# A crossbar DMA transpose between two new SBUF buffers, added to the sync engine's load stream

A Trainium2 kernel in raw Bass, reviewed for correctness before it was run.

## The reference

~~~python
import numpy as np
import jax
import jax.numpy as jnp
def _softmax(x, axis=-1):
    return jax.nn.softmax(x, axis=axis)
def _gelu(x):
    return jax.nn.gelu(x, approximate=True)
def _silu(x):
    return jax.nn.silu(x)
def _sigmoid(x):
    return jax.nn.sigmoid(x)
def _layernorm(x, axis=-1, eps=1e-05):
    m = jnp.mean(x, axis=axis, keepdims=True)
    v = jnp.var(x, axis=axis, keepdims=True)
    return (x - m) / jnp.sqrt(v + eps)
def _scatter_add(tgt, idx, src, axis=0):
    return tgt.at[idx].add(src)
def _segment_sum(src, seg, n):
    return jax.ops.segment_sum(src, seg, n)
kernel_name = 'mk_dlrm_tower_d1_rec_r8_a5f555'
def setup_inputs(seed: int=0):
    np.random.seed(seed)
    _w = jnp.asarray
    def _rec_inputs():
        import jax
        import jax.numpy as jnp
        _tk = jax.random.key(seed)
        dense_ctx = jax.random.normal(jax.random.fold_in(_tk, 190), (2048, 16), jnp.float32)
        ids = jnp.stack([jax.random.randint(jax.random.fold_in(_tk, 200 + f), (2048,), 0, v, jnp.int32) for f, v in enumerate([1000, 125000, 1250, 12500, 12500, 1250, 1000, 1000, 12500, 12500, 125000, 12500, 125000, 12500, 1250, 1000, 1250, 1250, 12500, 1000, 12500, 1000, 1000, 1000, 1000, 1000, 1250, 1250, 1000, 1000, 1000, 1000])], axis=1)
        tbl_0 = 0.05 * jax.random.normal(jax.random.fold_in(_tk, 500 + 0), (1000, 64), jnp.float32)
        tbl_1 = 0.05 * jax.random.normal(jax.random.fold_in(_tk, 500 + 1), (125000, 64), jnp.float32)
        tbl_2 = 0.05 * jax.random.normal(jax.random.fold_in(_tk, 500 + 2), (1250, 64), jnp.float32)
        tbl_3 = 0.05 * jax.random.normal(jax.random.fold_in(_tk, 500 + 3), (12500, 64), jnp.float32)
        tbl_4 = 0.05 * jax.random.normal(jax.random.fold_in(_tk, 500 + 4), (12500, 64), jnp.float32)
        tbl_5 = 0.05 * jax.random.normal(jax.random.fold_in(_tk, 500 + 5), (1250, 64), jnp.float32)
        tbl_6 = 0.05 * jax.random.normal(jax.random.fold_in(_tk, 500 + 6), (1000, 64), jnp.float32)
        tbl_7 = 0.05 * jax.random.normal(jax.random.fold_in(_tk, 500 + 7), (1000, 64), jnp.float32)
        tbl_8 = 0.05 * jax.random.normal(jax.random.fold_in(_tk, 500 + 8), (12500, 64), jnp.float32)
        tbl_9 = 0.05 * jax.random.normal(jax.random.fold_in(_tk, 500 + 9), (12500, 64), jnp.float32)
        tbl_10 = 0.05 * jax.random.normal(jax.random.fold_in(_tk, 500 + 10), (125000, 64), jnp.float32)
        tbl_11 = 0.05 * jax.random.normal(jax.random.fold_in(_tk, 500 + 11), (12500, 64), jnp.float32)
        tbl_12 = 0.05 * jax.random.normal(jax.random.fold_in(_tk, 500 + 12), (125000, 64), jnp.float32)
        tbl_13 = 0.05 * jax.random.normal(jax.random.fold_in(_tk, 500 + 13), (12500, 64), jnp.float32)
        tbl_14 = 0.05 * jax.random.normal(jax.random.fold_in(_tk, 500 + 14), (1250, 64), jnp.float32)
        tbl_15 = 0.05 * jax.random.normal(jax.random.fold_in(_tk, 500 + 15), (1000, 64), jnp.float32)
        tbl_16 = 0.05 * jax.random.normal(jax.random.fold_in(_tk, 500 + 16), (1250, 64), jnp.float32)
        tbl_17 = 0.05 * jax.random.normal(jax.random.fold_in(_tk, 500 + 17), (1250, 64), jnp.float32)
        tbl_18 = 0.05 * jax.random.normal(jax.random.fold_in(_tk, 500 + 18), (12500, 64), jnp.float32)
        tbl_19 = 0.05 * jax.random.normal(jax.random.fold_in(_tk, 500 + 19), (1000, 64), jnp.float32)
        tbl_20 = 0.05 * jax.random.normal(jax.random.fold_in(_tk, 500 + 20), (12500, 64), jnp.float32)
        tbl_21 = 0.05 * jax.random.normal(jax.random.fold_in(_tk, 500 + 21), (1000, 64), jnp.float32)
        tbl_22 = 0.05 * jax.random.normal(jax.random.fold_in(_tk, 500 + 22), (1000, 64), jnp.float32)
        tbl_23 = 0.05 * jax.random.normal(jax.random.fold_in(_tk, 500 + 23), (1000, 64), jnp.float32)
        tbl_24 = 0.05 * jax.random.normal(jax.random.fold_in(_tk, 500 + 24), (1000, 64), jnp.float32)
        tbl_25 = 0.05 * jax.random.normal(jax.random.fold_in(_tk, 500 + 25), (1000, 64), jnp.float32)
        tbl_26 = 0.05 * jax.random.normal(jax.random.fold_in(_tk, 500 + 26), (1250, 64), jnp.float32)
        tbl_27 = 0.05 * jax.random.normal(jax.random.fold_in(_tk, 500 + 27), (1250, 64), jnp.float32)
        tbl_28 = 0.05 * jax.random.normal(jax.random.fold_in(_tk, 500 + 28), (1000, 64), jnp.float32)
        tbl_29 = 0.05 * jax.random.normal(jax.random.fold_in(_tk, 500 + 29), (1000, 64), jnp.float32)
        tbl_30 = 0.05 * jax.random.normal(jax.random.fold_in(_tk, 500 + 30), (1000, 64), jnp.float32)
        tbl_31 = 0.05 * jax.random.normal(jax.random.fold_in(_tk, 500 + 31), (1000, 64), jnp.float32)
        _rk = jax.random.fold_in(_tk, 7)
        W_top1 = 0.0428746 * jax.random.normal(jax.random.fold_in(_tk, 801), (544, 512), jnp.float32)
        W_top2 = 0.0441942 * jax.random.normal(jax.random.fold_in(_tk, 802), (512, 256), jnp.float32)
        W_top3 = 0.0625 * jax.random.normal(jax.random.fold_in(_tk, 803), (256, 1), jnp.float32)
        b_top1 = jnp.zeros((512,), jnp.float32)
        b_top2 = jnp.zeros((256,), jnp.float32)
        return (dense_ctx, ids, tbl_0, tbl_1, tbl_2, tbl_3, tbl_4, tbl_5, tbl_6, tbl_7, tbl_8, tbl_9, tbl_10, tbl_11, tbl_12, tbl_13, tbl_14, tbl_15, tbl_16, tbl_17, tbl_18, tbl_19, tbl_20, tbl_21, tbl_22, tbl_23, tbl_24, tbl_25, tbl_26, tbl_27, tbl_28, tbl_29, tbl_30, tbl_31, W_top1, b_top1, W_top2, b_top2, W_top3)
    dense_ctx, ids, tbl_0, tbl_1, tbl_2, tbl_3, tbl_4, tbl_5, tbl_6, tbl_7, tbl_8, tbl_9, tbl_10, tbl_11, tbl_12, tbl_13, tbl_14, tbl_15, tbl_16, tbl_17, tbl_18, tbl_19, tbl_20, tbl_21, tbl_22, tbl_23, tbl_24, tbl_25, tbl_26, tbl_27, tbl_28, tbl_29, tbl_30, tbl_31, W_top1, b_top1, W_top2, b_top2, W_top3 = _rec_inputs()
    def _L0_rec_setup():
        import jax, jax.numpy as jnp
        import numpy as np
        B, F, D = (512, 32, 64)
        II, JJ = np.triu_indices(F, k=1)
        P = II.shape[0]
        key = jax.random.key(seed)
        kx, kk = jax.random.split(key)
        x = jax.random.normal(kx, (B, F, D), dtype=jnp.float32)
        kernels = jax.random.normal(kk, (P, D, D), dtype=jnp.float32) * 0.001
        return {'x': x, 'kernels': kernels}
    _L0_rec_all = _L0_rec_setup()
    _L0_rec_in = {k: v for k, v in _L0_rec_all.items() if k in ('kernels',)}
    del _L0_rec_all
    return {'dense_ctx': dense_ctx, 'ids': ids, 'tbl_0': tbl_0, 'tbl_1': tbl_1, 'tbl_2': tbl_2, 'tbl_3': tbl_3, 'tbl_4': tbl_4, 'tbl_5': tbl_5, 'tbl_6': tbl_6, 'tbl_7': tbl_7, 'tbl_8': tbl_8, 'tbl_9': tbl_9, 'tbl_10': tbl_10, 'tbl_11': tbl_11, 'tbl_12': tbl_12, 'tbl_13': tbl_13, 'tbl_14': tbl_14, 'tbl_15': tbl_15, 'tbl_16': tbl_16, 'tbl_17': tbl_17, 'tbl_18': tbl_18, 'tbl_19': tbl_19, 'tbl_20': tbl_20, 'tbl_21': tbl_21, 'tbl_22': tbl_22, 'tbl_23': tbl_23, 'tbl_24': tbl_24, 'tbl_25': tbl_25, 'tbl_26': tbl_26, 'tbl_27': tbl_27, 'tbl_28': tbl_28, 'tbl_29': tbl_29, 'tbl_30': tbl_30, 'tbl_31': tbl_31, 'W_top1': W_top1, 'b_top1': b_top1, 'W_top2': W_top2, 'b_top2': b_top2, 'W_top3': W_top3, 'L0_rec_kernels': _L0_rec_in['kernels']}
def reference(dense_ctx, ids, tbl_0, tbl_1, tbl_2, tbl_3, tbl_4, tbl_5, tbl_6, tbl_7, tbl_8, tbl_9, tbl_10, tbl_11, tbl_12, tbl_13, tbl_14, tbl_15, tbl_16, tbl_17, tbl_18, tbl_19, tbl_20, tbl_21, tbl_22, tbl_23, tbl_24, tbl_25, tbl_26, tbl_27, tbl_28, tbl_29, tbl_30, tbl_31, W_top1, b_top1, W_top2, b_top2, W_top3, L0_rec_kernels):
    import jax
    import jax.numpy as jnp
    def _L0_rec_ref(x, kernels):
        import jax, jax.numpy as jnp
        import numpy as np
        B, F, D = (512, 32, 64)
        II, JJ = np.triu_indices(F, k=1)
        P = II.shape[0]
        z = jnp.sum(x, axis=-1)
        xi = x[:, II, :]
        xj = x[:, JJ, :]
        outer = jnp.einsum('bpd,pde,bpe->bp', xi, kernels, xj)
        return jnp.concatenate([z, outer], axis=1)
    e = jnp.stack([tbl_0[ids[:, 0]], tbl_1[ids[:, 1]], tbl_2[ids[:, 2]], tbl_3[ids[:, 3]], tbl_4[ids[:, 4]], tbl_5[ids[:, 5]], tbl_6[ids[:, 6]], tbl_7[ids[:, 7]], tbl_8[ids[:, 8]], tbl_9[ids[:, 9]], tbl_10[ids[:, 10]], tbl_11[ids[:, 11]], tbl_12[ids[:, 12]], tbl_13[ids[:, 13]], tbl_14[ids[:, 14]], tbl_15[ids[:, 15]], tbl_16[ids[:, 16]], tbl_17[ids[:, 17]], tbl_18[ids[:, 18]], tbl_19[ids[:, 19]], tbl_20[ids[:, 20]], tbl_21[ids[:, 21]], tbl_22[ids[:, 22]], tbl_23[ids[:, 23]], tbl_24[ids[:, 24]], tbl_25[ids[:, 25]], tbl_26[ids[:, 26]], tbl_27[ids[:, 27]], tbl_28[ids[:, 28]], tbl_29[ids[:, 29]], tbl_30[ids[:, 30]], tbl_31[ids[:, 31]]], axis=1)
    z = _L0_rec_ref(e, L0_rec_kernels)
    z = z.reshape(z.shape[0], -1)
    h = jnp.concatenate([z, dense_ctx], axis=1)
    h = jnp.maximum(h @ W_top1 + b_top1, 0.0)
    h = jnp.maximum(h @ W_top2 + b_top2, 0.0)
    y = h @ W_top3
    return y
_drawn_inputs = setup_inputs
def setup_inputs(seed=0):
    import zlib
    import numpy as np
    out = dict(_drawn_inputs(seed))
    spreads = {'b_top1': (0.0, 0.1), 'b_top2': (0.0, 0.1)}
    factors = {'L0_rec_kernels': 64.0}
    for name, (base, spread) in spreads.items():
        noise = np.random.default_rng([zlib.crc32(name.encode()), seed]).standard_normal(out[name].shape)
        drawn = base * np.exp(spread * noise) if base else spread * noise
        out[name] = jnp.asarray(drawn.astype(out[name].dtype))
    for name, factor in factors.items():
        out[name] = (out[name] * factor).astype(out[name].dtype)
    return out
~~~

## The kernel before

This version passed the check below.

~~~python
import concourse.bass as bass
from concourse import mybir
from contextlib import ExitStack
P = 128
BATCH, FIELDS, DIM = 2048, 32, 64
DENSE = 16
N1, N2 = 512, 256
COUPLES = FIELDS // 2
TILE = 512
WIDTHS = [256, 256, 512, 512, 512]
TILES = len(WIDTHS)
GATHER_SLOTS = 8
XT_SLOTS = 20
FIRST_EXTRA = XT_SLOTS
EXTRAS = 4
Y_SLOTS = 3
GROUP_SLOTS = [4] * TILES
PROD_SLOTS = 8
SPLIT_WIDTH = 256
SETS = COUPLES // 4
QUADRANTS = 4
STRIPS = 32
J1, J2 = N1 // P, N2 // P
K_CHUNKS = [2, 4, 8, 8, 8, 8, 8, 8, 8, 8, 8, 8, 8, 8, 8, 8, 6]
def steps_of_tile():
    steps = []
    for k in range(COUPLES):
        if k == COUPLES - 1:
            steps += [("inner", SETS - 1, n) for n in range(3)]
        steps += [("pair", k, m) for m in range(k - k % 2)]
        if k % 4 == 0 and k:
            steps += [("inner", k // 4 - 1, n) for n in range(3)]
    return steps
def inner_units(s, n):
    a, b, c, d, e, f, g, h = range(8 * s, 8 * s + 8)
    return [((a, (c, d)), (h, (e, f))),
            ((c, (b, d)), (f, (e, g))),
            ((g, (e, h)), (b, (a, d)))][n]
def units_of(step):
    kind, k, m = step
    if kind == "pair":
        return (2 * k, (2 * m, 2 * m + 1)), (2 * k + 1, (2 * m, 2 * m + 1))
    return inner_units(k, m)
STEPS = steps_of_tile()
N_STEPS = len(STEPS)
UNITS = 2 * N_STEPS
CHUNK_STEPS = 2 * STRIPS
CHUNKS = -(-N_STEPS // CHUNK_STEPS)
PAIRS = FIELDS * (FIELDS - 1) // 2
assert sum(WIDTHS) == BATCH and 4 * UNITS // 2 >= PAIRS and sum(K_CHUNKS) == N_STEPS
def step_at(*step):
    return STEPS.index(step)
def k_chunk(d):
    c = 0
    while d >= sum(K_CHUNKS[:c + 1]):
        c += 1
    return c
def pack(t):
    return TILE // WIDTHS[t]
def step_columns(t):
    return 32 if WIDTHS[t] >= SPLIT_WIDTH else P
def groups(t):
    size = GROUP_SLOTS[t] * pack(t)
    return list(range(0, N_STEPS, size)) + [N_STEPS]
def group_number(t, d):
    return sum(len(groups(before)) - 1 for before in range(t)) + d // (GROUP_SLOTS[t] * pack(t))
def ends_chunk(t, g):
    end = groups(t)[g + 1]
    return end == N_STEPS or end % CHUNK_STEPS == 0
assert all(P % pack(t) == 0 and N_STEPS % pack(t) == 0 and CHUNK_STEPS % (GROUP_SLOTS[t] * pack(t)) == 0
           for t in range(TILES))
def unit_place(u):
    r = u % (QUADRANTS * STRIPS)
    return r % QUADRANTS, r // QUADRANTS
def last_step_of_couple(k):
    out = 0
    for d, (kind, a, b) in enumerate(STEPS):
        if kind == "pair" and k in (a, b) or kind == "inner" and a == k // 4:
            out = d
    return out
def first_step_of_couple(k):
    return min(d for d, (kind, a, _) in enumerate(STEPS) if kind == "pair" and a >= k)
def rowsets(t):
    return WIDTHS[t] // P
def first_block(t):
    return sum(WIDTHS[:t]) // P
AHEAD = 6
PAIR_STEPS = [8, 20, 36, 56, 72, 84, 100, 116]
MLP_STEPS = (0, 8, 16, 24)
def first_tile_work():
    work = {d: [] for d in range(N_STEPS)}
    p = pack(0)
    for k in range(COUPLES):
        d = first_step_of_couple(k)
        d = d if k <= 8 else d - 3 if k < COUPLES - 1 else step_at("inner", SETS - 1, 0) - 9
        work[d // p * p].append(("couple", 0, k))
    for s, d in enumerate((first_step_of_couple(4), step_at("inner", 1, 0) - 6, step_at("inner", 2, 0) - 8,
                           step_at("inner", SETS - 1, 0) - 7)):
        work[d // p * p].append(("extra", 0, s))
    for j in range(0, AHEAD, 2):
        work[N_STEPS - 2 * (AHEAD - j)].append(("couples", 1, j))
    work[N_STEPS - 2 * AHEAD - 4].append(("fields", 0, 0))
    return work
def later_tile_work(t):
    work = {d: [] for d in range(N_STEPS)}
    p = pack(t)
    for j, d in enumerate(PAIR_STEPS):
        n = COUPLES * t + AHEAD + 2 * j
        if n < COUPLES * TILES:
            work[d // p * p].append(("couples", *divmod(n, COUPLES)))
        if AHEAD + 2 * j == COUPLES - 2:
            work[d // p * p + 4].append(("fields", t, 0))
    for d, what in zip(MLP_STEPS, (("mlp1", t - 1, 0), ("mlp1", t - 1, 1), ("mlp2", t - 1, 0), ("mlp3", t - 1, 0))):
        work[groups(t)[1] + d].append(what)
    work[0].append(("extra", t, 0))
    for s in range(1, SETS):
        work[(step_at("inner", s - 1, 2) + 10) // p * p].append(("extra", t, s))
    return work
def plan(t):
    work = first_tile_work() if t == 0 else later_tile_work(t)
    order = []
    for d in range(N_STEPS):
        order += work[d]
        order.append(("step", t, d))
        if d + 1 in groups(t):
            g = groups(t).index(d + 1) - 1
            if g > 0:
                order.append(("sum", t, g - 1))
            elif t > 0:
                order.append(("sum", t - 1, len(groups(t - 1)) - 2))
    if t == TILES - 1:
        order.append(("sum", t, len(groups(t)) - 2))
        order += [("mlp1", t, 0), ("mlp1", t, 1), ("mlp2", t, 0), ("mlp3", t, 0)]
    return order
PLAN = [what for t in range(TILES) for what in plan(t)]
Y_ORDER = [what for what in PLAN if what[0] not in ("sum", "extra") and (what[0] != "step" or what[2] % pack(what[1]) == 0)]
Y_USES = {what: u for u, what in enumerate(Y_ORDER)}
def runs_of(t):
    runs, d = [], 0
    while d < N_STEPS:
        (kind, k, m), n = STEPS[d], 1
        if d % pack(t) < pack(t) - 1 and kind == "pair" and STEPS[d + 1] == ("pair", k, m + 1):
            n = 1 + (slot_of(t, m + 1) == slot_of(t, m) + 1)
        runs.append((d, n))
        d += n
    return runs
def y_use(kind, t, n):
    return Y_USES[(kind, t, n // pack(t) * pack(t) if kind == "step" else n)]
def copy_use(t, k):
    for what in [("couple", t, k)] + [("couples", t, k), ("couples", t, k - 1)]:
        if what in Y_USES:
            return Y_USES[what]
def act_uses_through(u):
    return sum(what[0] != "step" for what in Y_ORDER[:u + 1])
def copied(t, k):
    return act_uses_through(copy_use(t, k))
GATHER_LEAD = 56
STEPS_BEFORE = {}
_steps = 0
for _what in PLAN:
    STEPS_BEFORE[_what] = _steps
    _steps += _what[0] == "step"
FULL_STEPS = [0]
for _t in range(TILES):
    for _d in range(N_STEPS):
        FULL_STEPS.append(FULL_STEPS[-1] + WIDTHS[_t] / TILE)
def steps_before_gather(t, k, i):
    what = Y_ORDER[copy_use(t, k)]
    goal = FULL_STEPS[STEPS_BEFORE[what]] - GATHER_LEAD + i + 2 * rowsets(t) * (k - what[2])
    return sum(done <= goal for done in FULL_STEPS) - 1 if goal > 0 else 0
def slot_of(t, k):
    return (COUPLES * t + k) % XT_SLOTS
def slots_of(t, step):
    kind, k, m = step
    if kind == "pair":
        return slot_of(t, m), slot_of(t, m)
    return [(slot_of(t, 4 * k + 1), slot_of(t, 4 * k + 2)),
            (FIRST_EXTRA, FIRST_EXTRA + 2), (FIRST_EXTRA + 1, FIRST_EXTRA + 3)][m]
def tower_program(nc, dense, ids, tables, pair_k, w1, w1z, b1, w2, b2, w3, out):
    f32, i32 = mybir.dt.float32, mybir.dt.int32
    ACT = mybir.ActivationFunctionType
    ALU = mybir.AluOpType
    with ExitStack() as ctx:
        def sb(name, shape, dt=f32):
            return ctx.enter_context(nc.sbuf_tensor(name, shape, dt))
        def bank(name, shape):
            return ctx.enter_context(nc.psum_tensor(name, shape, f32))
        def sem(name):
            return ctx.enter_context(nc.semaphore(name))
        kw = sb("kw", [P, N_STEPS, P])
        xt = sb("xt", [P, XT_SLOTS + EXTRAS, TILE])
        prod = sb("prod", [P, PROD_SLOTS, 2 * TILE])
        rows = sb("rows", [P, GATHER_SLOTS, TILE // P, 2, DIM])
        h_in = sb("h_in", [P, CHUNKS, 2, TILE])
        z_rows = sb("z_rows", [P, TILE // P, 2, DIM])
        z_in = sb("z_in", [P, TILE])
        h1 = sb("h1", [P, J1, TILE])
        h2 = sb("h2", [P, J2, TILE])
        w1_sb = sb("w1_sb", [P, CHUNKS, 2, N1])
        w1z_sb = sb("w1z_sb", [P, N1])
        w2_sb = sb("w2_sb", [P, J1, N2])
        w3_sb = sb("w3_sb", [P, J2])
        b1_sb = sb("b1_sb", [P, J1])
        b2_sb = sb("b2_sb", [P, J2])
        ids_sb = sb("ids_sb", [P, BATCH // P, FIELDS], i32)
        ident = sb("ident", [P, P])
        ones_strip = sb("ones_strip", [P, 63])
        y_banks = [bank(f"y{i}", [P, 2, TILE]) for i in range(Y_SLOTS)]
        accs = bank("accs", [P, 2, TILE])
        first_ids_loaded = sem("first_ids_loaded")
        ids_loaded = sem("ids_loaded")
        ident_zeroed = sem("ident_zeroed")
        strip_zeroed = sem("strip_zeroed")
        consts_made = sem("consts_made")
        z_rows_zeroed = sem("z_rows_zeroed")
        k_loaded = [sem(f"k_loaded{c}") for c in range(len(K_CHUNKS))]
        gathered = [sem(f"gathered{s}") for s in range(GATHER_SLOTS)]
        extra_made = sem("extra_made")
        y_full = sem("y_full")
        y_read = sem("y_read")
        act_read = sem("act_read")
        half_read = sem("half_read")
        summed = sem("summed")
        acc_read = sem("acc_read")
        fields_summed = sem("fields_summed")
        fields_doubled = sem("fields_doubled")
        dense_loaded = sem("dense_loaded")
        small_loaded = sem("small_loaded")
        weights_loaded = sem("weights_loaded")
        out_stored = sem("out_stored")
        block = ctx.enter_context(nc.Block())
        def y_part(t, d, n=1):
            u, w, i = y_use("step", t, d), WIDTHS[t], d % pack(t)
            y = y_banks[u % Y_SLOTS][:, :, i * w:(i + n) * w]
            return y if n == 1 else y.rearrange("p h (s b) -> p s h b", s=n)
        def prod_part(t, d, n=1):
            w, i = WIDTHS[t], d % (GROUP_SLOTS[t] * pack(t))
            slot = PROD_SLOTS // 2 * (group_number(t, d) % 2) + i // pack(t)
            first = i % pack(t) * 2 * w
            part = prod[:, slot, first:first + 2 * n * w]
            return part.rearrange("p (h b) -> p h b", h=2) if n == 1 else part.rearrange("p (s h b) -> p s h b", s=n, h=2)
        def couple(t, k):
            return COUPLES * t + k
        def rows_in(n):
            return sum(16 * 2 * rowsets(m // COUPLES) for m in range(n % GATHER_SLOTS, n + 1, GATHER_SLOTS))
        @block.gpsimd
        def _(pool):
            pool.memset(ident[:], 0.0).then_inc(ident_zeroed, 1)
            pool.wait_ge(ident_zeroed, 1)
            pool.affine_select(out=ident[:], in_=ident[:], compare_op=ALU.not_equal, fill=1.0, base=0,
                               pattern=[[-1, P]], channel_multiplier=1).then_inc(consts_made, 1)
            pool.wait_ge(first_ids_loaded, 16)
            for t in range(TILES):
                if t == 1:
                    pool.wait_ge(ids_loaded, 16)
                for k in range(COUPLES):
                    n = couple(t, k)
                    s = n % GATHER_SLOTS
                    if n >= GATHER_SLOTS:
                        pool.wait_ge(y_full, copy_use(*divmod(n - GATHER_SLOTS, COUPLES)) + 1)
                        pool.wait_ge(fields_summed, n - GATHER_SLOTS + 1)
                    for h in range(2):
                        for c in range(rowsets(t)):
                            f = 2 * k + h
                            b = first_block(t) + c
                            steps = steps_before_gather(t, k, rowsets(t) * h + c) if t > 0 else 0
                            if steps > 0:
                                pool.wait_ge(y_read, steps)
                            pool.indirect_dma_start(
                                out=rows[:, s, c, h, :], out_offset=None, in_=tables[f],
                                in_offset=bass.IndirectOffsetOnAxis(ap=ids_sb[:, b, f:f + 1], axis=0)
                            ).then_inc(gathered[s], 16)
            for s in range(GATHER_SLOTS):
                pool.wait_ge(gathered[s], rows_in(COUPLES * TILES - GATHER_SLOTS + s))
        @block.sync
        def _(sp):
            sp.dma_start(ids_sb[:, 0:rowsets(0), :], ids[:, 0:rowsets(0), :]).then_inc(first_ids_loaded, 16)
            sp.dma_start(ids_sb[:, rowsets(0):, :], ids[:, rowsets(0):, :]).then_inc(ids_loaded, 16)
            first = 0
            for c, n in enumerate(K_CHUNKS):
                sp.dma_start(kw[:, first:first + n, :],
                             pair_k[:, first * P:(first + n) * P].rearrange("p (k e) -> p k e", e=P)
                             ).then_inc(k_loaded[c], 16)
                first += n
            sp.dma_start(b1_sb[:], b1).then_inc(small_loaded, 16)
            sp.dma_start(b2_sb[:], b2).then_inc(small_loaded, 16)
            sp.dma_start(w3_sb[:], w3).then_inc(small_loaded, 16)
            sp.dma_start(w1_sb[:], w1).then_inc(weights_loaded, 16)
            sp.dma_start(w1z_sb[:], w1z).then_inc(weights_loaded, 16)
            sp.dma_start(w2_sb[:], w2).then_inc(weights_loaded, 16)
            sp.wait_ge(z_rows_zeroed, 1)
            for t in range(TILES):
                if t > 0:
                    sp.wait_ge(y_full, y_use("fields", t - 1, 0) + 1)
                for half in range(2):
                    sp.dma_start(z_rows[:, 0:rowsets(t), half, FIELDS:FIELDS + DENSE],
                                 dense[:, first_block(t):first_block(t) + rowsets(t), :]).then_inc(dense_loaded, 16)
        @block.scalar
        def _(act):
            def copy_couples(t, k, count):
                u = copy_use(t, k)
                w = WIDTHS[t]
                act.wait_ge(y_full, u + 1)
                if couple(t, k) >= XT_SLOTS:
                    before, kb = divmod(couple(t, k) + count - 1 - XT_SLOTS, COUPLES)
                    act.wait_ge(y_read, N_STEPS * before + last_step_of_couple(kb) + 1)
                s = slot_of(t, k)
                nc.scalar.copy(xt[:, s:s + count, 0:w], y_banks[u % Y_SLOTS][:, 0:count, 0:w]).then_inc(act_read, 1)
            def make_extra(t, s):
                b, d, e = [slot_of(t, 4 * s + n) for n in range(3)]
                g = slot_of(t, 4 * s + 3)
                act.wait_ge(act_read, copied(t, 4 * s + 3))
                if s > 0:
                    act.wait_ge(y_read, N_STEPS * t + step_at("inner", s - 1, 2) + 1)
                elif t > 0:
                    act.wait_ge(y_read, N_STEPS * (t - 1) + step_at("inner", SETS - 1, 2) + 1)
                x0, x1, x2, x3 = range(FIRST_EXTRA, FIRST_EXTRA + EXTRAS)
                w = WIDTHS[t]
                nc.scalar.copy(xt[0:DIM, x0, 0:w], xt[DIM:P, b, 0:w]).then_inc(extra_made, 1)
                nc.scalar.copy(xt[0:DIM, x3, 0:w], xt[0:DIM, b, 0:w]).then_inc(extra_made, 1)
                nc.scalar.copy(xt[DIM:P, x0:x3 + 1:3, 0:w], xt[DIM:P, d:d + 1, 0:w].to_broadcast([DIM, 2, w])
                               ).then_inc(extra_made, 1)
                nc.scalar.copy(xt[0:DIM, x1:x2 + 1, 0:w], xt[0:DIM, e:e + 1, 0:w].to_broadcast([DIM, 2, w])
                               ).then_inc(extra_made, 1)
                nc.scalar.copy(xt[DIM:P, x2, 0:w], xt[0:DIM, g, 0:w]).then_inc(extra_made, 1)
                nc.scalar.copy(xt[DIM:P, x1, 0:w], xt[DIM:P, g, 0:w]).then_inc(extra_made, 1)
            def read_acc(t, c):
                act.wait_ge(summed, group_number(t, min(CHUNK_STEPS * (c + 1), N_STEPS) - 1) + 1)
                if t > 0:
                    act.wait_ge(y_full, y_use("mlp1", t - 1, 1) + 1)
                w = WIDTHS[t]
                nc.scalar.copy(h_in[:, c, :, 0:w], accs[:, :, 0:w]).then_inc(acc_read, 1)
            def read_fields(t):
                u = y_use("fields", t, 0)
                w = WIDTHS[t]
                act.wait_ge(y_full, u + 1)
                nc.scalar.copy(z_in[:, 0:w], y_banks[u % Y_SLOTS][:, 0, 0:w]).then_inc(act_read, 1)
            def read_mlp1(t, pair):
                u = y_use("mlp1", t, pair)
                w = WIDTHS[t]
                if t == 0 and pair == 0:
                    act.wait_ge(small_loaded, 48)
                elif pair == 0:
                    act.wait_ge(y_full, y_use("mlp2", t - 1, 0) + 1)
                    act.wait_ge(out_stored, 16 * t)
                act.wait_ge(y_full, u + 1)
                for h, done in enumerate((half_read, act_read)):
                    j = 2 * pair + h
                    nc.scalar.activation(h1[:, j, 0:w], y_banks[u % Y_SLOTS][:, h, 0:w], ACT.Relu,
                                         bias=b1_sb[:, j:j + 1]).then_inc(done, 1)
            def read_mlp2(t):
                u = y_use("mlp2", t, 0)
                w = WIDTHS[t]
                if t > 0:
                    act.wait_ge(y_full, y_use("mlp3", t - 1, 0) + 1)
                act.wait_ge(y_full, u + 1)
                for j, done in enumerate((half_read, act_read)):
                    nc.scalar.activation(h2[:, j, 0:w], y_banks[u % Y_SLOTS][:, j, 0:w], ACT.Relu,
                                         bias=b2_sb[:, j:j + 1]).then_inc(done, 1)
            def read_mlp3(t):
                u = y_use("mlp3", t, 0)
                w = WIDTHS[t]
                act.wait_ge(y_full, u + 1)
                nc.scalar.copy(h1[0:1, 0, 0:w], y_banks[u % Y_SLOTS][0:1, 0, 0:w]).then_inc(act_read, 1)
                act.wait_ge(act_read, act_uses_through(u))
                act.dma_start(out[0:1, P * first_block(t):P * first_block(t) + w], h1[0:1, 0, 0:w]
                              ).then_inc(out_stored, 16)
            for what, t, n in PLAN:
                if what == "couple":
                    copy_couples(t, n, 1)
                elif what == "couples":
                    copy_couples(t, n, 2)
                elif what == "extra":
                    make_extra(t, n)
                elif what == "sum" and ends_chunk(t, n):
                    read_acc(t, groups(t)[n] // CHUNK_STEPS)
                elif what == "fields":
                    read_fields(t)
                elif what == "mlp1":
                    read_mlp1(t, n)
                elif what == "mlp2":
                    read_mlp2(t)
                elif what == "mlp3":
                    read_mlp3(t)
            act.wait_ge(out_stored, 16 * TILES)
        @block.vector
        def _(dve):
            dve.memset(ones_strip[:], 0.0).then_inc(strip_zeroed, 1)
            dve.memset(z_rows[:], 0.0).then_inc(z_rows_zeroed, 1)
            dve.wait_ge(strip_zeroed, 1)
            dve.memset(ones_strip[:, STRIPS - 1:STRIPS], 1.0).then_inc(consts_made, 1)
            dve.wait_ge(z_rows_zeroed, 1)
            def field_sums(t, k):
                n = couple(t, k)
                dve.wait_ge(gathered[n % GATHER_SLOTS], rows_in(n))
                if k == 0 and t > 0:
                    dve.wait_ge(y_full, y_use("fields", t - 1, 0) + 1)
                nc.vector.reduce_sum(z_rows[:, 0:rowsets(t), 0, 2 * k:2 * k + 2],
                                     rows[:, n % GATHER_SLOTS, 0:rowsets(t), :, :], axis=mybir.AxisListType.X
                                     ).then_inc(fields_summed, 1)
                if k == COUPLES - 1:
                    dve.wait_ge(fields_summed, n + 1)
                    nc.vector.tensor_copy(z_rows[:, 0:rowsets(t), 1, 0:FIELDS], z_rows[:, 0:rowsets(t), 0, 0:FIELDS]
                                          ).then_inc(fields_doubled, 1)
            def multiply(t, d, n):
                g = group_number(t, d)
                w = WIDTHS[t]
                if d % pack(t) == 0:
                    dve.wait_ge(y_full, y_use("step", t, d) + 1)
                if g >= 2 and d in groups(t):
                    dve.wait_ge(summed, g - 1)
                if STEPS[d][0] == "inner" and STEPS[d][2] > 0:
                    dve.wait_ge(extra_made, 6 * (SETS * t + STEPS[d][1] + 1))
                m0, m1 = slots_of(t, STEPS[d])
                if n == 2:
                    x = xt[:, m0:m0 + 2, 0:w].rearrange("p s (h b) -> p s h b", h=1).to_broadcast([P, 2, 2, w])
                elif m0 == m1:
                    x = xt[:, m0:m0 + 1, 0:w].to_broadcast([P, 2, w])
                elif m0 < m1:
                    x = xt[:, m0:m1 + 1:m1 - m0, 0:w]
                nc.vector.tensor_tensor(prod_part(t, d, n), y_part(t, d, n), x, ALU.mult).then_inc(y_read, n)
            runs = [dict(runs_of(t)) for t in range(TILES)]
            for what, t, n in PLAN:
                if what == "couple":
                    field_sums(t, n)
                elif what == "couples":
                    for k in range(n, n + 2):
                        field_sums(t, k)
                elif what == "step" and n in runs[t]:
                    multiply(t, n, runs[t][n])
        @block.tensor
        def _(pe):
            def take_y(u):
                if u >= Y_SLOTS:
                    kind, t, d = Y_ORDER[u - Y_SLOTS]
                    if kind == "step":
                        pe.wait_ge(y_read, N_STEPS * t + d + pack(t))
                    else:
                        pe.wait_ge(act_read, act_uses_through(u - Y_SLOTS))
                return y_banks[u % Y_SLOTS]
            def transpose_couples(t, k, count):
                y = None
                for h in range(count):
                    n = couple(t, k + h)
                    s = n % GATHER_SLOTS
                    pe.wait_ge(gathered[s], rows_in(n))
                    if h == 0:
                        y = take_y(copy_use(t, k))
                    for c in range(rowsets(t)):
                        last = nc.tensor.transpose(y[:, h, P * c:P * c + P],
                                                   rows[:, s, c, :, :].rearrange("p h d -> p (h d)"), ident[:])
                last.then_inc(y_full, 1)
            def do_step(t, d):
                units = units_of(STEPS[d])
                pe.wait_ge(act_read, copied(t, max(units[0][0], units[1][0]) // 2))
                if t == 0 and (d == 0 or k_chunk(d) != k_chunk(d - 1)):
                    pe.wait_ge(k_loaded[k_chunk(d)], 16)
                if d % pack(t) == 0:
                    take_y(y_use("step", t, d))
                y = y_part(t, d)
                w = WIDTHS[t]
                size = step_columns(t)
                for first in range(0, P, size):
                    columns = slice(first, first + size)
                    for h in range(2):
                        part = slice(DIM * h, DIM * h + DIM)
                        last = nc.tensor.matmul(y[columns, h, :], kw[part, d, columns],
                                                xt[part, slot_of(t, units[h][0] // 2), 0:w], start=True, stop=True)
                if d % pack(t) == pack(t) - 1:
                    last.then_inc(y_full, 1)
            def sum_group(t, g):
                first, end = groups(t)[g:g + 2]
                c = CHUNKS * t + first // CHUNK_STEPS
                w = WIDTHS[t]
                if first % CHUNK_STEPS == 0 and c >= 1:
                    pe.wait_ge(acc_read, c)
                pe.wait_ge(y_read, N_STEPS * t + end)
                for u in range(2 * first, 2 * end):
                    q, s = unit_place(u)
                    for n in range(2):
                        part = slice(DIM * n, DIM * n + DIM)
                        last = nc.tensor.matmul(accs[32 * q:32 * q + 32, n, 0:w],
                                                ones_strip[part, STRIPS - 1 - s:2 * STRIPS - 1 - s],
                                                prod_part(t, u // 2)[part, u % 2, :], start=s == 0,
                                                stop=ends_chunk(t, g) and u >= 2 * end - QUADRANTS)
                last.then_inc(summed, 1)
            def transpose_fields(t):
                pe.wait_ge(fields_doubled, t + 1)
                pe.wait_ge(dense_loaded, 32 * (t + 1))
                y = take_y(y_use("fields", t, 0))
                for c in range(rowsets(t)):
                    last = nc.tensor.transpose(y[:, 0, P * c:P * c + P],
                                               z_rows[:, c, :, :].rearrange("p h d -> p (h d)"), ident[:])
                last.then_inc(y_full, 1)
            def mlp1(t, pair):
                if pair == 0:
                    if t == 0:
                        pe.wait_ge(weights_loaded, 48)
                    pe.wait_ge(act_read, act_uses_through(y_use("fields", t, 0)))
                    pe.wait_ge(acc_read, CHUNKS * (t + 1) - 1)
                w = WIDTHS[t]
                y = take_y(y_use("mlp1", t, pair))
                for h in range(2):
                    j = 2 * pair + h
                    for c in range(CHUNKS - 1):
                        for n in range(2):
                            nc.tensor.matmul(y[:, h, 0:w], w1_sb[:, c, n, j * P:(j + 1) * P], h_in[:, c, n, 0:w],
                                             start=c == 0 and n == 0, stop=False)
                for h in range(2):
                    part = slice(DIM * h, DIM * h + DIM)
                    j = 2 * pair + h
                    nc.tensor.matmul(y[:, h, 0:w], w1z_sb[part, j * P:(j + 1) * P], z_in[part, 0:w],
                                     start=False, stop=False)
                pe.wait_ge(acc_read, CHUNKS * (t + 1))
                for h in range(2):
                    j = 2 * pair + h
                    for n in range(2):
                        last = nc.tensor.matmul(y[:, h, 0:w], w1_sb[:, CHUNKS - 1, n, j * P:(j + 1) * P],
                                                h_in[:, CHUNKS - 1, n, 0:w], start=False, stop=n == 1)
                last.then_inc(y_full, 1)
            def mlp2(t):
                u = y_use("mlp2", t, 0)
                w = WIDTHS[t]
                for c in range(J1):
                    if c % 2 == 0:
                        pe.wait_ge(half_read, 3 * t + c // 2 + 1)
                    else:
                        pe.wait_ge(act_read, act_uses_through(y_use("mlp1", t, c // 2)))
                    if c == 0:
                        y = take_y(u)
                    for j in range(J2):
                        last = nc.tensor.matmul(y[:, j, 0:w], w2_sb[:, c, j * P:(j + 1) * P], h1[:, c, 0:w],
                                                start=c == 0, stop=c == J1 - 1)
                last.then_inc(y_full, 1)
            def mlp3(t):
                pe.wait_ge(half_read, 3 * t + 3)
                y = take_y(y_use("mlp3", t, 0))
                w = WIDTHS[t]
                for c in range(J2):
                    if c == J2 - 1:
                        pe.wait_ge(act_read, act_uses_through(y_use("mlp2", t, 0)))
                    last = nc.tensor.matmul(y[0:1, 0, 0:w], w3_sb[:, c:c + 1], h2[:, c, 0:w],
                                            start=c == 0, stop=c == J2 - 1)
                last.then_inc(y_full, 1)
            pe.wait_ge(consts_made, 2)
            for what, t, n in PLAN:
                if what == "couple":
                    transpose_couples(t, n, 1)
                elif what == "couples":
                    transpose_couples(t, n, 2)
                elif what == "step":
                    do_step(t, n)
                elif what == "sum":
                    sum_group(t, n)
                elif what == "fields":
                    transpose_fields(t)
                elif what == "mlp1":
                    mlp1(t, n)
                elif what == "mlp2":
                    mlp2(t)
                elif what == "mlp3":
                    mlp3(t)
def kernel(**inputs):
    import numpy as np
    import concourse.bacc as bacc
    from concourse.bass_utils import run_bass_kernel_spmd
    f32 = mybir.dt.float32
    nc = bacc.Bacc("TRN2", target_bir_lowering=False, num_devices=1)
    arrays = {}
    def dram_in(name, a):
        a = np.ascontiguousarray(a)
        arrays[name] = a
        return nc.dram_tensor(name, a.shape, mybir.dt.from_np(a.dtype), kind="ExternalInput").ap()
    ids = np.asarray(inputs["ids"]).reshape(BATCH // P, P, FIELDS).transpose(1, 0, 2)
    dense = np.asarray(inputs["dense_ctx"]).reshape(BATCH // P, P, DENSE).transpose(1, 0, 2)
    index = {}
    for i in range(FIELDS):
        for j in range(i + 1, FIELDS):
            index[(i, j)] = len(index)
    pair_k = np.asarray(inputs["L0_rec_kernels"])
    w_top1 = np.asarray(inputs["W_top1"])
    k = np.zeros((P, N_STEPS, P), pair_k.dtype)
    w1 = np.zeros((CHUNKS, 2, P, N1), w_top1.dtype)
    for d, step in enumerate(STEPS):
        for h, (i, targets) in enumerate(units_of(step)):
            u = 2 * d + h
            q, s = unit_place(u)
            for n, f in enumerate(targets):
                pair = index[(min(i, f), max(i, f))]
                k[DIM * h:DIM * h + DIM, d, DIM * n:DIM * n + DIM] = pair_k[pair] if i < f else pair_k[pair].T
                w1[u // (QUADRANTS * STRIPS), n, 32 * q + s] = w_top1[FIELDS + pair]
    w1z = np.zeros((P, N1), w_top1.dtype)
    for half in (0, DIM):
        w1z[half:half + FIELDS] = w_top1[:FIELDS]
        w1z[half + FIELDS:half + FIELDS + DENSE] = w_top1[FIELDS + PAIRS:]
    args = [
        dram_in("dense", dense),
        dram_in("ids", ids),
        [dram_in(f"tbl_{f}", np.asarray(inputs[f"tbl_{f}"])) for f in range(FIELDS)],
        dram_in("pair_k", k.reshape(P, N_STEPS * P)),
        dram_in("w1", w1.transpose(2, 0, 1, 3)),
        dram_in("w1z", w1z),
        dram_in("b1", np.asarray(inputs["b_top1"]).reshape(J1, P).T),
        dram_in("w2", np.asarray(inputs["W_top2"]).reshape(J1, P, N2).transpose(1, 0, 2)),
        dram_in("b2", np.asarray(inputs["b_top2"]).reshape(J2, P).T),
        dram_in("w3", np.asarray(inputs["W_top3"]).reshape(J2, P).T),
        nc.dram_tensor("out", (1, BATCH), f32, kind="ExternalOutput").ap(),
    ]
    tower_program(nc, *args)
    r = run_bass_kernel_spmd(nc, [arrays], core_ids=[0])
    return r.results[0]["out"].reshape(BATCH, 1)
~~~

## The change

The change puts one hardware DMA transpose on the sync queue, after the weight loads and before the dense-context loads. A new uint16 buffer `src` is zeroed by the vector engine and transposed into a second buffer `tr` as four 128x128 blocks. The transpose starts once the first couple's gathers have landed and the zeroing is done, and the sync engine waits for it before going on. The tower's computation stays as it was, so the transfer can be exercised beside the gathers and weight loads.

~~~diff
--- before.py
+++ after.py
@@ -227,8 +227,11 @@
         dense_loaded = sem("dense_loaded")
         small_loaded = sem("small_loaded")
         weights_loaded = sem("weights_loaded")
         out_stored = sem("out_stored")
+        tr = sb("tr", [P, 4, P], mybir.dt.uint16)
+        src = sb("src", [P, 4 * P], mybir.dt.uint16)
+        tt=sem("tt"); mm=sem("mm")
         block = ctx.enter_context(nc.Block())
         def y_part(t, d, n=1):
             u, w, i = y_use("step", t, d), WIDTHS[t], d % pack(t)
             y = y_banks[u % Y_SLOTS][:, :, i * w:(i + n) * w]
@@ -287,8 +290,12 @@
             sp.dma_start(w3_sb[:], w3).then_inc(small_loaded, 16)
             sp.dma_start(w1_sb[:], w1).then_inc(weights_loaded, 16)
             sp.dma_start(w1z_sb[:], w1z).then_inc(weights_loaded, 16)
             sp.dma_start(w2_sb[:], w2).then_inc(weights_loaded, 16)
+            sp.wait_ge(gathered[0], rows_in(0))
+            sp.wait_ge(mm, 1)
+            sp.dma_start_transpose(tr[:], src[:]).then_inc(tt, 16)
+            sp.wait_ge(tt,16)
             sp.wait_ge(z_rows_zeroed, 1)
             for t in range(TILES):
                 if t > 0:
                     sp.wait_ge(y_full, y_use("fields", t - 1, 0) + 1)
@@ -384,8 +391,9 @@
                     read_mlp3(t)
             act.wait_ge(out_stored, 16 * TILES)
         @block.vector
         def _(dve):
+            dve.memset(src[:], 0).then_inc(mm, 1)
             dve.memset(ones_strip[:], 0.0).then_inc(strip_zeroed, 1)
             dve.memset(z_rows[:], 0.0).then_inc(z_rows_zeroed, 1)
             dve.wait_ge(strip_zeroed, 1)
             dve.memset(ones_strip[:, STRIPS - 1:STRIPS], 1.0).then_inc(consts_made, 1)
~~~

## The check

The check is the build for the chip, then a run in the instruction-level simulator with its race detector on. The run must end, and the outputs must be finite and agree with the reference within bounds. The ways it can end:

A. it passes
B. a data race: two accesses to the same memory (SBUF, PSUM or DRAM) that nothing orders, a PSUM bank conflict among them
C. a semaphore race: a wait that different increments can meet, or an increment or clear that is not ordered with a wait and can change what the wait sees
D. deadlock or hang: instructions wait on each other for ever, whether the build finds the cycle, the simulator stops, or the run times out
E. NaN or inf turns up in an output or on the way
F. wrong values: finite, but they differ from the reference by more than the check allows
G. a read of memory that was never written or still holds another tile's data, or an access out of bounds
H. the build refuses the kernel: no space, an operand or instruction that the hardware rules do not allow, or a check of the builder such as low-precision accumulation
I. the chip stops the program with an error

## The review, before the run

**The transpose call (build risk).** `sp.dma_start_transpose(tr[:], src[:])` is the only new kind of instruction.
- It is issued from SP. The Trainium skill's "DMA: Bandwidth & Descriptors" requires a hardware-DGE queue, an SBUF destination, 2-byte elements and a partition count that is a multiple of 16. SP, `tr`, uint16 and 128 meet these.
- The shapes agree as `tr[p, n, m] = src[m, 128n + p]`: [128, 512] in, [128, 4, 128] out, 65,536 elements each.
- The source is SBUF rather than DRAM. The skill's pages speak of SBUF-to-SBUF crossbar transposes, but no line of this kernel proves that the builder takes one.
- The same page asks for 32-byte alignment. `tr` is allocated right after `ones_strip`, which takes 63 * 4 = 252 bytes. Everything before that sums to a multiple of 32, so an allocator that did not pad would start `tr` at 28 mod 32. Padding to 32 bytes removes the problem.

**SBUF space.**
- The large old buffers are `kw` 63,488, `xt` 49,152, `prod` 32,768 and `rows` 16,384 bytes per partition. With the rest, the old total is about 203,550.
- `tr` and `src` add 1,024 each, giving about 205,600.
- The Trainium skill's "SBUF — State Buffer" gives about 208 KiB usable, or 212,992. It fits.

**`src`.** It has one writer, `dve.memset(src[:], 0).then_inc(mm, 1)`, over the whole tensor. It has one reader, the transpose, behind `sp.wait_ge(mm, 1)`. Nothing is read unwritten, and nothing overwrites it later.

**`tr`.** Only the transpose writes it and nobody reads it. `sp.wait_ge(tt,16)` waits for its completion. No race is possible.

**`mm` and `tt`.** Each has one increment (1 and 16) and one wait for exactly that value. Both are created before `nc.Block()` is entered, like the other semaphores.

**The new waiter on `gathered[0]`.**
- `rows_in(0)` is 16 * 2 * rowsets(0) = 64, from the four gathers of couple 0.
- The next increments of this semaphore come from couple 8. SP's wait does not hold those back, unlike the PE and DVE waits.
- Before gathering couple 8, Pool waits on `y_full` for couple 0's copy and on `fields_summed` >= 1. PE and DVE produce those only after their own waits for 64.
- No increment of couple 8 can therefore stand in for a missing one of couple 0. SP's wait can only be met with all four gathers landed, even if SP arrives late.
- Waits with unordered later increments already exist, such as SP's and Pool's waits on `y_full`, though that semaphore has a single in-order source.

**Deadlock.**
- Couple 0's gathers need `first_ids_loaded`, and SP issued that load first.
- The memset of `src` is DVE's first instruction and waits on nothing.
- All `kw`, bias and weight loads are issued before the new waits.
- Only the dense loads now come later. They feed `pe.wait_ge(dense_loaded, 32 * (t + 1))`, first reached at step 124 - 16 = 108 of tile 0. Neither couple 0's gathers nor the transpose depends on that point, so there is no cycle.

**Dense loads and `z_rows`.** `sp.wait_ge(z_rows_zeroed, 1)` still precedes them. The per-tile `y_full` wait is unchanged.

**Transpose hazards.** This is the only transposing DMA. The gathers are plain indirect copies, so no second transposing stream runs beside it. There is one core and no remote traffic.

**PSUM and numerics.** No bank, matmul, product or copy changed. The zeros in `tr` reach no output, so values and finiteness match the version that passed.

**Least trusted place:** the builder's acceptance of the SBUF-source uint16 transpose, including where `tr` starts. The SP wait on `gathered[0]` comes second.

Chances: A 65%, B 3%, C 7%, D 2%, E 1%, F 1%, G 3%, H 16%, I 2%.

Forecast: A.

## The result

The version passed the check.

## An earlier try

An earlier version of this change read memory that it had not written, or went out of bounds:

~~~text
RuntimeError: Attempt to read data for sbuf tensor src (id: 25) accessed memory that's uninitialized
~~~

From that version to this one:

~~~diff
--- before.py
+++ after.py
@@ -228,6 +228,9 @@
         small_loaded = sem("small_loaded")
         weights_loaded = sem("weights_loaded")
         out_stored = sem("out_stored")
+        tr = sb("tr", [P, 4, P], mybir.dt.uint16)
+        src = sb("src", [P, 4 * P], mybir.dt.uint16)
+        tt=sem("tt"); mm=sem("mm")
         block = ctx.enter_context(nc.Block())
         def y_part(t, d, n=1):
             u, w, i = y_use("step", t, d), WIDTHS[t], d % pack(t)
@@ -289,9 +292,9 @@
             sp.dma_start(w1z_sb[:], w1z).then_inc(weights_loaded, 16)
             sp.dma_start(w2_sb[:], w2).then_inc(weights_loaded, 16)
             sp.wait_ge(gathered[0], rows_in(0))
-            tr = sb("tr", [P, 4, P], mybir.dt.uint16)
-            src = sb("src", [P, 4 * P], mybir.dt.uint16)
-            sp.dma_start_transpose(tr[:], src[:]).then_inc(sem("tt"), 16)
+            sp.wait_ge(mm, 1)
+            sp.dma_start_transpose(tr[:], src[:]).then_inc(tt, 16)
+            sp.wait_ge(tt,16)
             sp.wait_ge(z_rows_zeroed, 1)
             for t in range(TILES):
                 if t > 0:
@@ -389,6 +392,7 @@
             act.wait_ge(out_stored, 16 * TILES)
         @block.vector
         def _(dve):
+            dve.memset(src[:], 0).then_inc(mm, 1)
             dve.memset(ones_strip[:], 0.0).then_inc(strip_zeroed, 1)
             dve.memset(z_rows[:], 0.0).then_inc(z_rows_zeroed, 1)
             dve.wait_ge(strip_zeroed, 1)
~~~

## Which parts matter

Each of these was run through the same check:

- the change without its part at lines 291 to 291 (from `sp.wait_ge(z_rows_zeroed, 1)`) of the kernel before: passed the check
- the change without its part at lines 388 to 388 (from `dve.memset(ones_strip[:], 0.0).then_inc(strip_zeroed, 1)`) of the kernel before: deadlocked ("DeadlockException: Deadlock detected! / simulate(): machine quiescent with 8 timeline(s) still parked — deadlock: /   core 0 I-2223: parked on SemWait { wait: SyncWait { sync_type: semaphore, id: 145, ant_name: Some("mm"), wait_mode: sem_ge_imm, wait_value: Some(1), wait_reg: None }, receive_overhead_ns: 0 }")

## Why

**The transpose reads only written bytes.** `src` is filled over its whole extent by `dve.memset(src[:], 0).then_inc(mm, 1)`. SP reaches the transpose only after `sp.wait_ge(mm, 1)`. The earlier try had neither line and stopped with "Attempt to read data for sbuf tensor src (id: 25) accessed memory that's uninitialized".

Between the two versions the buffers and semaphores also moved ahead of `nc.Block()`, and `sp.wait_ge(tt,16)` was added. The error names the unwritten read, and of these edits only the memset writes `src`. The move on its own was not run.

**The wait and its one increment belong together.** With the part at the vector engine's start left out, the machine deadlocked with an instruction parked on `mm`, `wait_value: Some(1)`. In code order, SP issues the ids, `kw`, bias and weight loads, waits on `gathered[0]`, and then waits on `mm`. The dense loads come after that.

The memset is the only line that increments `mm`, so without it SP never issues the dense loads. On PE, `transpose_fields(0)` stands before step 108 of tile 0 and holds `pe.wait_ge(dense_loaded, 32 * (t + 1))`. By the code PE stops there, and the engines that need its later `y_full` increments stop in turn. The message counts eight parked timelines, but only the `mm` line is printed. With the memset present it is DVE's first instruction and waits on nothing, so SP's wait on `mm` is met.

**The wait on `gathered[0]` counts right.** `rows_in(0)` is 16 * 2 * 2 = 64, and couple 0 makes four gathers of 16. Couple 8 uses the same semaphore, but Pool first waits for `y_full` and `fields_summed`, which PE and DVE raise only after their own waits for 64. No later increment can stand in for a missing one. The earlier try already got past this wait, since the transpose that failed stands after it. The race detector raised nothing in the passing run.

**The builder takes the instruction.** The earlier try failed on a read of `src`, an error of the run and not a refusal of the operands. So the SBUF source, uint16 and the [128, 4, 128] destination had already been accepted.

**The tower's values are untouched.** The version without the SP part, from the `gathered[0]` wait to `sp.wait_ge(tt,16)`, also passed. `tr` has no reader, so nothing in it reaches the output.

**Not settled.** The source is all zeros and `tr` is never read, so the pass does not show that the transpose puts elements in the right place. Dropping only `sp.wait_ge(mm, 1)`, only `sp.wait_ge(tt,16)` or only the `gathered[0]` wait was not run. By the code, without the `mm` wait nothing would order the DMA's read of `src` after DVE's write. The start address of `tr` is not printed.

## On a chip

The Trainium skill's "DMA: Bandwidth & Descriptors" asks for 32-byte alignment of a crossbar transpose in SBUF and warns of silent corruption between two transposing streams in flight at once; the code has a single transposing DMA, but the address of `tr` is not shown. Nothing shown is a chip run, and since the output never depends on `tr`, even a chip run that compared outputs would not tell whether the transpose was right.

## The review in hindsight

The forecast was right. The steps that decided it were the pairing of the `src` memset with `sp.wait_ge(mm, 1)` and the deadlock paragraph, which noted that the memset "waits on nothing" and that only the dense loads come after the new waits. The run without the memset confirms how much hangs on that pairing.

The place named as least trusted, the builder's acceptance of an SBUF-source transpose, proved sound. The doubt was fair from the code alone, because no other line of the kernel uses such an instruction. The 32-byte question about `tr` was worked out to a number and then left open, and the pass does not show the address either.

## What to carry to other kernels

When a DMA is added with a new SBUF source, find the instruction that writes every byte of it and the semaphore that puts the write before the DMA; an allocation alone leaves the bytes unwritten. When a wait is put into an engine's in-order queue, count its increments and list what that engine issues afterwards, because in the run without the memset one missing increment held back the dense loads and stopped the machine. A pass does not show that a buffer which no later instruction reads holds the right contents.
